# A change to a kernel

A Trainium2 kernel in raw Bass. Each change is traced through the code before it is run; then its result is given, and at the end why.

## The inputs

The reference program's inputs, by name, type and shape:

~~~text
x: float32 [16, 128, 512]
ctx_2048: float32 [16, 128, 512]
g_xattn: float32 [2]
g_ffn: float32 [2]
L0_xattn_q_w: float32 [512, 2048]
L0_xattn_q_b: float32 [2048]
L0_xattn_k_w: float32 [512, 2048]
L0_xattn_k_b: float32 [2048]
L0_xattn_v_w: float32 [512, 2048]
L0_xattn_v_b: float32 [2048]
L0_xattn_ki_w: float32 [512, 2048]
L0_xattn_ki_b: float32 [2048]
L0_xattn_vi_w: float32 [512, 2048]
L0_xattn_vi_b: float32 [2048]
L0_xattn_o_w: float32 [2048, 512]
L0_xattn_o_b: float32 [512]
L0_xattn_nq_s: float32 [2048]
L0_xattn_nkt_s: float32 [2048]
L0_xattn_nki_s: float32 [2048]
L0_ffn_gate_weight: float32 [8, 512]
L0_ffn_gate_up_weights: float32 [8, 704, 512]
L0_ffn_down_weights: float32 [8, 512, 352]
L0_ffn_shared_gate_up: float32 [1408, 512]
L0_ffn_shared_down: float32 [512, 704]
L1_xattn_Wq: float32 [512, 512]
L1_xattn_bq: float32 [512]
L1_xattn_Wk: float32 [512, 512]
L1_xattn_bk: float32 [512]
L1_xattn_Wv: float32 [512, 512]
L1_xattn_bv: float32 [512]
L1_xattn_Wo: float32 [512, 512]
L1_xattn_bo: float32 [512]
L1_ffn_w1: float32 [2048, 512]
L1_ffn_b1: float32 [2048]
L1_ffn_w2: float32 [512, 2048]
L1_ffn_b2: float32 [512]
~~~

## The kernel

This version passes the check below. Parts that the changes do not touch are left out, as marked.

~~~python
from contextlib import ExitStack
import concourse.bass as bass
from concourse import mybir
P = 128
F32 = mybir.dt.float32
F32R = mybir.dt.float32r
I32 = mybir.dt.int32
ALU = mybir.AluOpType
ACT = mybir.ActivationFunctionType
AX = mybir.AxisListType
BLK = 512
TPB = BLK // P
# ... lines 13 to 15 left out
def f32(ap):
    return ap.bitcast(F32)
def l0_attention(nc, new_sem, x, ctxT, W, carry, spare, next_W, x1):
    T, D = x.shape
    KC = D // P
    H = W["q_w"].shape[1] // P
    NBLK = T // BLK
    G = H // 4
    ORDER = [("k", g) for g in range(G)] + [("v", 0)] + [("q", g) for g in range(G)] + [("v", g) for g in range(1, G)]
    AT = {kg: i for i, kg in enumerate(ORDER)}
    O0 = 3 * G
    NW = 4 * G
    NP = 4 * O0
# ... lines 29 to 33 left out
    with ExitStack() as c:
        def sb(name, shape, dt=F32):
            return c.enter_context(nc.sbuf_tensor("a_" + name, shape, dt))
        def sem(name):
            return new_sem("a_" + name)
# ... lines 39 to 43 left out
        w_raw = sb("w_raw", [P, 2, KC, BLK])
        w_hl = sb("w_hl", [P, 2, 2, KC, BLK], F32R)
        a_hl = sb("a_hl", [P, 2, KC, BLK], F32R)
        c_hl = sb("c_hl", [P, 2, KC, BLK], F32R)
# ... lines 48 to 53 stand in the diff
        sq = sb("sq", [P, 2, BLK])
        ssum = sb("ssum", [P, BLK])
        rk = sb("rk", [P, TPB])
        rk_diag = sb("rk_diag", [P, TPB, P])
# ... lines 58 to 63 left out
        tg_ob = sb("tg_ob", [P, D])
        gate = sb("gate", [P, 1])
        tg = sb("tg", [P, 1])
# ... lines 67 to 71 left out
        rden = sb("rden", [P, 4, 4])
        q_b, k_b, v_b, nk, nq = (vecs[:, n, :] for n in range(5))
        const_in = sem("const_in")
        const_made = sem("const_made")
# ... lines 76 to 81 stand in the diff
        c_high = sem("c_high")
        c_split = sem("c_split")
        x_in = [sem(f"x_in{s}") for s in range(2)]
        r_in = [sem(f"r_in{s}") for s in range(4)]
# ... lines 86 to 112 left out
        pt_copied = sem("pt_copied")
        av_ready = sem("av_ready")
        av_copied = sem("av_copied")
        a_high = sem("a_high")
# ... lines 117 to 123 stand in the diff
        def by_columns(w):
            return w.rearrange("(k p) (g n) -> g p k n", p=P, n=BLK)
        names = {"k": "ki_w", "v": "vi_w", "q": "q_w"}
        groups = ([by_columns(W[names[kind]])[g] for kind, g in ORDER]
# ... lines 128 to 132 left out
        ctx_t = ctxT.rearrange("(k p) (b t) -> k b p t", p=P, t=BLK)
        residual = [xr[:, 0, :], xr[:, 1, :], sq[:, 0, :], sq[:, 1, :]]
        NA = 4 * G - 1
        NSQ = H - 1
        def square_slot_free(n):
            return 0 if n < 2 else max(1, n - 2)
# ... lines 139 to 147 stand in the diff
                sp.wait_ge(w_split, n + 1)
                sp.dma_start(w_raw[:, i % 2], groups[i]).then_inc(w_in[i % 2], 16)
# ... lines 150 to 160 stand in the diff
                    if j < 2:
                        sp.wait_ge(x_out[j], 16 * t + 16)
                    else:
                        sp.wait_ge(h_turned, TPB * t + j - 1)
# ... lines 165 to 167 left out
                for i in range(NW):
                    if i + 2 < NW or not last:
                        load_w(NW * t + i + 2, (i + 2) % NW)
                    if 0 < i < 3:
                        load_x(i + 1)
                    if i == O0 - 1:
                        for j in range(TPB):
# ... lines 175 to 178 left out
                            sp.dma_start(residual[j], x_t[j][t]).then_inc(r_in[j], 16)
                    if last and i == O0 + 1:
# ... lines 181 to 186 left out
                                sp.wait_ge(x_out[j], 16 * NBLK)
                            sp.dma_start(y_next[:, TPB * b:TPB * (b + 1), :], x1_b[b]).then_inc(next_in, 16)
                    if i in (O0 - 2, O0 - 1) and not last:
# ... lines 190 to 196 stand in the diff
            block_of_tokens(NBLK - 1, True)
            sp.wait_ge(next_in, 16 * (NBLK - 1 + len(raw_half(spare, next_W))))
            for j in range(TPB):
                sp.wait_ge(x_out[j], 16 * NBLK + 16)
        @block.gpsimd
        def _(pool):
            for j in range(TPB):
                pool.sem_inc(x_out[j], 16)
            pool.sem_inc(sq_added, 1)
            pool.sem_inc(ss_ready, 1)
# ... lines 207 to 210 left out
                               pattern=[[-1, P]], channel_multiplier=1).then_inc(const_made, 1)
            def w_low(n, i):
                pool.wait_ge(w_high, n + 1)
# ... lines 214 to 219 stand in the diff
                pool.wait_ge(w_high, n + 1)
                ins = pool.tensor_tensor(w_hl[:, s, 1, k], w_raw[:, s, k], f32(w_hl[:, s, 0, k]), ALU.subtract)
                if k == KC - 1:
                    ins.then_inc(w_split, 1)
            def c_low(n, k):
                pool.wait_ge(c_high, n + k + 1)
# ... lines 226 to 232 stand in the diff
                def add_square(half, n):
                    if n == 0:
                        return
# ... lines 236 to 243 left out
                    pool.tensor_tensor(ssum[:], first, sq[:, n % 2, :], ALU.add).then_inc(sq_added, 1)
# ... lines 245 to 248 left out
                for i in range(NW):
# ... lines 250 to 253 left out
                    if i < O0 and ORDER[i][0] in "kq":
# ... lines 255 to 260 left out
                    if i == O0 - 1:
                        for u in range(NU):
# ... lines 263 to 266 left out
                            if u % 4 == 3 and not last:
                                c_low(KC * t + KC, u // 4)
                            if u in O_LOW:
                                w_low_part(NW * t + i + 2, i + 2, O_LOW.index(u))
                    elif i + 2 < NW or not last:
                        w_low(NW * t + i + 2, (i + 2) % NW)
            with pool.Fori(0, NBLK - 1) as t:
                block_of_tokens(t, False)
# ... lines 275 to 282 stand in the diff
            def w_high_quarter(loads, i, k):
                if k == 0:
                    act.wait_ge(w_in[i % 2], 16 * loads)
                ins = act.activation(w_hl[:, i % 2, 0, k], w_raw[:, i % 2, k], ACT.Copy)
                if k == KC - 1:
                    ins.then_inc(w_high, 1)
            def c_high_part(loads, k):
# ... lines 290 to 297 stand in the diff
                    half = "kq".index(ORDER[i][0])
                    n = 4 * ORDER[i][1] + j
                    bias = (k_b, q_b)[half][:, n:n + 1]
# ... lines 301 to 306 left out
                def h_high_part(j):
                    act.wait_ge(h_turned, TPB * t + j + 1)
                    act.activation(a_hl[:, 0, :, j * P:(j + 1) * P],
                                   tr_ps[:, j % 2, :].rearrange("p (k n) -> p k n", k=KC), ACT.Copy)\
                        .then_inc(h_high, 1)
                def a_high_part(n):
# ... lines 313 to 316 left out
                    act.activation(a_hl[:, 0, n % 4, :], qT[:, n, :], ACT.Identity, bias=v_b[:, n:n + 1])\
                        .then_inc(a_high, 1)
                def attention():
                    for u in range(NU + AV_LAG):
                        if TURN_LAG <= u < NU + TURN_LAG:
                            m = u - TURN_LAG
                            act.wait_ge(pt_ready, NU * t + m + 1)
                            act.activation(probs[:, m % 4], tr_ps[:, m % 2, :].rearrange("p (h n) -> p h n", h=4),
                                           ACT.Copy).then_inc(pt_copied, 1)
                        if u < NU:
# ... lines 327 to 332 left out
                            if u in O_HIGH:
                                act.wait_ge(proj_ready, NP * t + NP)
                                w_high_quarter(NW // 2 * t + (O0 + 1) // 2 + 1, O0 + 1, O_HIGH.index(u))
                            if u % 4 == 3 and not last:
                                act.wait_ge(proj_ready, NP * t + NP)
                                c_high_part(KC // 2 * t + KC // 2 + u // 8 + 1, u // 4)
                        if AV_LAG <= u:
# ... lines 340 to 342 left out
                            act.activation(qT[:, 4 * g:4 * g + 4, b * P:(b + 1) * P],
                                           proj[:, m % 2, :].rearrange("p (h n) -> p h n", h=4), ACT.Copy)\
# ... lines 345 to 347 left out
                for i in range(NW):
                    if i < O0 and ORDER[i][0] in "kq":
                        for j in range(4):
                            square(i, j)
                    if O0 <= i < NW - 1:
                        for n in range(4 * (i - O0) + 4, 4 * (i - O0) + 7):
                            a_high_part(n)
                    if i < O0 - 1:
                        act.wait_ge(proj_ready, NP * t + 4 * i + 4)
                    elif O0 <= i < NW - 1:
                        act.wait_ge(a_used, NA * t + 4 * (i - O0) + 4)
                    elif i == NW - 1:
                        act.wait_ge(o_ready, TPB * t + TPB)
                    if i != O0 - 1 and (i + 2 < NW or not last):
                        w_high_part(NW // 2 * t + (i + 2) // 2 + 1, i % 2)
                    if O0 <= i < NW - 1:
                        a_high_part(4 * (i - O0) + 7)
# ... lines 365 to 367 left out
                    if i == O0 - 1:
# ... lines 369 to 371 left out
            block_of_tokens(NBLK - 1, True)
        @block.tensor
        def _(pe):
# ... lines 375 to 394 stand in the diff
                                left, right = (tok[:, own], col) if kind == "v" else (col[:, own], tok)
                                mm = pe.matmul(proj[:, j, :], left, right, start=(k == 0 and n == 0),
                                               stop=(k == KC - 1 and n == 2))
# ... lines 398 to 420 left out
                def scores(u):
# ... lines 422 to 429 left out
                    for y in range(4):
                        mm = pe.matmul(sc_ps[:, u % 2, y * P:(y + 1) * P], qT[:, 4 * g + y, own],
# ... lines 432 to 452 left out
                def project_out(i, k, tiles):
                    n = 4 * (i - O0) + k
                    pe.wait_ge(w_split, NW * t + i + 3)
                    pe.wait_ge(a_split, 4 * G * t + n + 1)
                    for j in tiles:
                        if n == 0 and j < 2:
                            pe.wait_ge(av_copied, NU * t + NU)
                        for m, (wp, ap) in enumerate(PASSES):
                            mm = pe.matmul(proj[:, j, :], a_hl[:, ap, k, j * P:(j + 1) * P],
                                           w_hl[:, i % 2, wp, k], start=(n == 0 and m == 0),
# ... lines 463 to 469 stand in the diff
                    if 0 < i < TPB:
                        for j in range(0 if i == 1 else i, i + 1):
                            turn_h(j)
# ... lines 473 to 478 left out
                for u in range(NU + AV_LAG):
                    if u < NU:
                        scores(u)
                    if u < 4:
                        project(O0 - 1, (u,))
                    if TURN_LAG <= u < NU + TURN_LAG:
                        turn_probs(u - TURN_LAG)
                    if u >= AV_LAG:
# ... lines 487 to 509 stand in the diff
                    n = TPB * t + j + 1
                    dve.wait_ge(x_in[s], 16 * (TPB // 2 * t + j // 2 + 1))
                    dve.bn_stats(stats[:, s, :], xr[:, s, :]).then_inc(ln_stats, 1)
                    dve.wait_ge(ln_stats, n)
                    dve.sem_inc(ln_seen, 1)
                    dve.bn_aggr(mv[:, s, :], stats[:, s, :]).then_inc(ln_mv, 1)
                    dve.wait_ge(ln_mv, n)
                    dve.tensor_scalar(rstd[:, s, :], mv[:, s, 1:2], LN_EPS, None, ALU.add).then_inc(ln_eps, 1)
                    dve.wait_ge(ln_rstd, n)
                    dve.tensor_scalar(xr[:, s, :], xr[:, s, :], mv[:, s, 0:1], rstd[:, s, :],
                                      ALU.subtract, ALU.mult).then_inc(ln_done, 1)
                def h_low_part(j):
                    own = slice(j * P, (j + 1) * P)
                    dve.wait_ge(h_high, TPB * t + j + 1)
                    dve.tensor_tensor(a_hl[:, 1, :, own], tr_ps[:, j % 2, :].rearrange("p (k n) -> p k n", k=KC),
                                      f32(a_hl[:, 0, :, own]), ALU.subtract).then_inc(h_split, 1)
                def take(i, j):
# ... lines 527 to 533 left out
                    if kind == "k":
                        ins = dve.tensor_scalar(kT[:, n, :], src, k_b[:, n:n + 1], nqk[:, n:n + 1], ALU.add, ALU.mult)
                    elif kind == "v":
                        ins = dve.tensor_copy(v[:, j, g * BLK:(g + 1) * BLK], src)
                    else:
                        ins = dve.tensor_scalar(qT[:, n, :], src, q_b[:, n:n + 1], None, ALU.add)
                    ins.then_inc(proj_copied, 1)
                def mean_square(half, dst, src, factor):
                    dve.wait_ge(ss_ready, 2 * t + half + 2)
                    dve.tensor_scalar(dst, src, factor / INNER, factor * RMS_EPS, ALU.mult, ALU.add)\
# ... lines 544 to 553 left out
                def a_low_part(n):
                    dve.wait_ge(a_high, 4 * G * t + n + 1)
                    dve.scalar_tensor_tensor(a_hl[:, 1, n % 4, :], qT[:, n, :], v_b[:, n:n + 1],
                                             f32(a_hl[:, 0, n % 4, :]), ALU.add, ALU.subtract).then_inc(a_split, 1)
                def attention():
                    for u in range(NU + 1):
                        if 1 <= u <= 4:
                            take(O0 - 1, u - 1)
                        if u < NU:
# ... lines 563 to 568 left out
                            dve.tensor_tensor(probs[:, u % 4], s, mx[:, u % 4].unsqueeze(2).to_broadcast([P, 4, P]),
                                              ALU.subtract).then_inc(s_sub, 1)
                        if u >= 1:
                            m = u - 1
                            dve.wait_ge(e_ready, NU * t + m + 1)
                            dve.tensor_reduce(den[:, m % 4], probs[:, m % 4], AX.X, ALU.add).then_inc(e_sum, 1)
# ... lines 575 to 580 left out
                for i in range(NW):
                    if i < TPB:
                        normalise_x(i)
                    if i < O0 - 1:
# ... lines 585 to 592 left out
                    if i < O0 and ORDER[i][0] == "q":
                        for n in range(4 * ORDER[i][1], 4 * ORDER[i][1] + 4):
                            normalise_k(n)
                    if i == AT["v", 1]:
                        mean_square(1, rq[:], sc_ps[:, 0, 0:TPB], float(P))
                    if i == O0 - 1:
                        attention()
# ... lines 600 to 612 stand in the diff
def raw_half(spare, W):
    gate_up, down = W
    F, D = down.shape
    KC = gate_up.shape[0] // P
# ... lines 617 to 624 left out
def l0_experts(nc, new_sem, x1, W, x_shared, rows, sorted_rows, expert_out, place, weight, carry, spare, next_W, next_ctx):
    T, D = x1.shape
    KC = D // P
    NT = T // P
    NBLK = T // BLK
    E = W["router"].shape[1]
# ... lines 631 to 633 left out
    NTILE = most_tiles(T, E)
    SLOTS = 3
# ... lines 636 to 643 left out
    with ExitStack() as c:
        def sb(name, shape, dt=F32):
            return c.enter_context(nc.sbuf_tensor("b_" + name, shape, dt))
        def sem(name):
            return new_sem("b_" + name)
# ... lines 649 to 675 left out
        gate = sb("gate", [P, 1])
        tg = sb("tg", [P, 1])
# ... lines 678 to 689 left out
        groups = sb("groups", [P, 1, E])
# ... lines 691 to 693 left out
        before = sb("before", [P, NTILE, E])
# ... lines 695 to 703 left out
        const_in = sem("const_in")
        const_made = sem("const_made")
        tg_ready = sem("tg_ready")
# ... lines 707 to 783 left out
        def _(sp):
# ... lines 785 to 791 left out
            sp.dma_start(r_raw[:], W["router"].rearrange("(k p) e -> p k e", p=P)).then_inc(const_in, 16)
            sp.dma_start(gate[:], W["gate"].to_broadcast([P, 1])).then_inc(const_in, 16)
# ... lines 794 to 839 left out
        def _(pool):
# ... lines 841 to 858 left out
            def low_parts(m):
                for k in range(KC):
                    pool.wait_ge(gu_high, KC * m + k + 1)
                    pool.tensor_tensor(gu_hl[:, m, 1, k, :], gu_raw[:, k, :], f32(gu_hl[:, m, 0, k, :]),
                                       ALU.subtract).then_inc(gu_split, 1)
                for k, (_, w) in enumerate(FCH):
                    pool.wait_ge(dn_high, NF * m + k + 1)
                    pool.tensor_tensor(dn_hl[0:w, m, 1, k, :], dn_raw[0:w, k, :], f32(dn_hl[0:w, m, 0, k, :]),
                                       ALU.subtract).then_inc(dn_split, 1)
            def a_low(step, par, f):
                w = FCH[f][1]
                pool.wait_ge(a_high, NF * step + f + 1)
                pool.tensor_tensor(a_hl[0:w, 1, f, :], prod[0:w, (NF * par + f) % 2, :], f32(a_hl[0:w, 0, f, :]),
                                   ALU.subtract).then_inc(a_split, 1)
# ... lines 873 to 887 left out
            def split_chunk(n):
# ... lines 889 to 897 left out
                pool.tensor_tensor(low, raw, f32(high), ALU.subtract).then_inc(e_low, 1)
            pool.sem_inc(a_split, 2)
            pool.sem_inc(prod_ready, 2)
# ... lines 901 to 924 left out
            pool.sem_inc(e_here, 1)
            for e in range(1, E):
                if e == 1:
                    pool.wait_ge(gu_ready, NF * SHARED)
                elif e == 2:
                    pool.wait_ge(y_ready, TPB * SHARED)
                else:
                    tiles = pool.value_load(ends_i[0:1, e - SLOTS:e - SLOTS + 1], min_val=0, max_val=NTILE)
                    pool.wait_ge(tile_down, tiles + 1)
                    pool.sem_inc(slot_free, 1)
# ... lines 935 to 939 left out
                pool.sem_inc(e_here, 1)
        @block.scalar
        def _(act):
            def gu_high_parts(m, chunks):
                for k in chunks:
                    if m:
                        act.wait_ge(gu_in[k], 16)
                    act.activation(gu_hl[:, m, 0, k, :], gu_raw[:, k, :], ACT.Copy).then_inc(gu_high, 1)
            def dn_high_parts(m):
                for k, (_, w) in enumerate(FCH):
                    if m:
                        act.wait_ge(dn_in[k], 16)
                    act.activation(dn_hl[0:w, m, 0, k, :], dn_raw[0:w, k, :], ACT.Copy).then_inc(dn_high, 1)
            def h_high_parts(u, s):
                for j in range(TPB):
                    act.wait_ge(h_turned, TPB * u + j + 1)
                    act.activation(h_hl[:, s, 0, :, j * P:(j + 1) * P],
                                   y_ps[:, j, :].rearrange("p (k n) -> p k n", k=KC), ACT.Copy).then_inc(h_high, 1)
# ... lines 958 to 963 left out
            def a_high_part(step, par, f):
                w = FCH[f][1]
                act.wait_ge(prod_ready, NF * step + f + 1 + 2)
                act.activation(a_hl[0:w, 0, f, :], prod[0:w, (NF * par + f) % 2, :], ACT.Copy).then_inc(a_high, 1)
# ... lines 968 to 970 left out
            def first_high(c):
# ... lines 972 to 974 left out
                act.activation(wts[0:w, 0, hi:hi + width], raw, ACT.Copy).then_inc(e_high, 1)
            gu_high_parts(0, range(KC))
            act.wait_ge(const_in, 32)
            act.activation(tg[:], gate[:], ACT.Tanh).then_inc(tg_ready, 1)
            act.activation(r_hl[:, 0], r_raw[:], ACT.Copy).then_inc(r_high, 1)
# ... lines 980 to 982 left out
            for step in range(SHARED):
                for f in range(NF):
# ... lines 985 to 990 left out
                    if step == SHARED - 1:
                        if f == 0:
                            act.wait_ge(y_ready, TPB * (SHARED - 1))
                        for c in FIRST_SPLIT[f]:
                            first_high(c)
# ... lines 996 to 998 left out
            def x_high_part(i):
# ... lines 1000 to 1002 left out
                act.activation(x_part(i, 0), y_ps[:, 0, :], ACT.Copy).then_inc(x_high, 1)
            def at_high_part(i):
# ... lines 1005 to 1007 left out
                act.activation(a_part(i, 0), y_ps[:, 1, 0:NF * P], ACT.Copy).then_inc(at_high, 1)
# ... lines 1009 to 1027 left out
        def _(pe):
# ... lines 1029 to 1035 left out
            def turn_block(b, step):
                def ready(j):
# ... lines 1038 to 1040 left out
                    elif b:
# ... lines 1042 to 1090 left out
            for step in range(SHARED):
# ... lines 1092 to 1115 left out
                def freed(j):
# ... lines 1117 to 1119 left out
                    elif step == SHARED_RANK:
# ... lines 1121 to 1170 left out
            pe.sem_inc(tile_down, 1)
# ... lines 1172 to 1184 left out
        def _(dve):
            def statistics(n):
# ... lines 1187 to 1193 left out
                dve.tensor_scalar(rstd[:, s, :], mv[:, s, 1:2], LN_EPS, None, ALU.add).then_inc(ln_eps, 1)
            def normalise(n):
# ... lines 1196 to 1200 left out
                dve.tensor_scalar(hs[:, n % TPB, :], y[:, n, :], mv[:, s, 0:1], rstd[:, s, :], ALU.subtract, ALU.mult)\
# ... lines 1202 to 1208 left out
            def h_low_parts(u, s):
                for j in range(TPB):
                    dve.wait_ge(h_high, TPB * u + j + 1)
                    dve.tensor_tensor(h_hl[:, s, 1, :, j * P:(j + 1) * P],
                                      y_ps[:, j, :].rearrange("p (k n) -> p k n", k=KC),
                                      f32(h_hl[:, s, 0, :, j * P:(j + 1) * P]), ALU.subtract).then_inc(h_split, 1)
# ... lines 1215 to 1224 left out
            def step_done(ins):
                steps[0] += 1
                ins.then_inc(route, 1)
# ... lines 1228 to 1230 left out
            def choose():
                dve.wait_ge(logits_taken, NBLK)
                step_done(dve.tensor_reduce(top[:], logit[:], AX.X, ALU.max))
                step_done(dve.tensor_tensor(left[:], logit[:], top[:].to_broadcast(every), ALU.subtract))
                dve.wait_ge(exp_ready, 1)
                step_done(dve.tensor_reduce(top[:], left[:], AX.X, ALU.add))
                step_done(dve.reciprocal(top[:], top[:]))
                step_done(dve.tensor_tensor(prob[:], left[:], top[:].to_broadcast(every), ALU.mult))
                for r in range(2):
# ... lines 1240 to 1246 left out
                    if r == 0:
                        step_done(dve.scalar_tensor_tensor(left[:], pick[:, 0], -2.0, prob[:], ALU.mult, ALU.add))
                dve.tensor_tensor(hit[:], pick[:, 0], pick[:, 1], ALU.add).then_inc(picks_ready, 1)
                dve.wait_ge(picks_ready, 1)
                dve.tensor_reduce(taken[:], hit[:].rearrange("p n e -> p e n"), AX.X, ALU.add).then_inc(picks_ready, 1)
                dve.wait_ge(tg_ready, 1)
                step_done(dve.tensor_scalar(weight[:], weight[:], tg[:], None, ALU.mult))
            def assign():
                dve.wait_ge(rank_ready, 1)
                count = y_ps[:, 1:2, 0:E]
                step_done(dve.tensor_scalar(groups[:], count, float(P - 1), None, ALU.add))
# ... lines 1258 to 1267 left out
                dve.sem_inc(rank_taken, 1)
# ... lines 1269 to 1282 left out
                dve.tensor_tensor(ring_slot[:], passed[:, :, 0], again[:], ALU.add).then_inc(experts_ready, 1)
# ... lines 1284 to 1293 left out
            dve.tensor_tensor(r_hl[:, 1], r_raw[:], f32(r_hl[:, 0]), ALU.subtract).then_inc(r_split, 1)
# ... lines 1295 to 1298 left out
            dve.wait_ge(tg_ready, 1)
# ... lines 1300 to 1333 left out
            def x_low_part(i):
                dve.wait_ge(x_high, i + 1)
                dve.tensor_tensor(x_part(i, 1), y_ps[:, 0, :], f32(x_part(i, 0)), ALU.subtract).then_inc(x_split, 1)
# ... lines 1337 to 1355 left out
def l1_attention(nc, new_sem, x_shared, expert_out, place, weight, carry, ctxT, W, w_ffn, woT, x2, qT, kT, vT, aT, sums):
    T, D = x2.shape
    KC = D // P
# ... lines 1359 to 1376 left out
    SLOTS = []
# ... lines 1378 to 1394 left out
    with ExitStack() as c:
        def sb(name, shape, dt=F32):
            return c.enter_context(nc.sbuf_tensor("p_" + name, shape, dt))
        def sem(name):
            return new_sem("p_" + name)
# ... lines 1400 to 1405 left out
        w_hl = sb("w_hl", [P, 3, 2, KC, D], F32R)
        c_hl = sb("c_hl", [P, 2, KC, BLK], F32R)
# ... lines 1408 to 1436 left out
        w_raw = early.rearrange("p (n k d) -> p n k d", n=3, k=KC)
        q_sb = early[:, 0:H * TQ].rearrange("p (h t) -> p h t", h=H)
        q_laid = early[:, H * TQ:3 * H * TQ].rearrange("p (s n m) -> p s n m", s=2, n=NJ * UN)
        const_in = sem("const_in")
        const_made = sem("const_made")
        masked = sem("masked")
        w_high = [sem(f"w_high{n}") for n in range(3)]
        w_split = [sem(f"w_split{n}") for n in range(3)]
        c_in = [sem(f"c_in{k}") for k in range(KC)]
        c_high = sem("c_high")
        c_split = sem("c_split")
# ... lines 1448 to 1490 left out
        ctx_t = ctxT.rearrange("(k p) (b t) -> k b p t", p=P, t=BLK)
# ... lines 1492 to 1520 left out
        def _(sp):
            def load_ctx(b, k):
                sp.wait_ge(c_split, KC * (b - 1) + k + 1)
                sp.dma_start(c_raw[:, k, :], ctx_t[k][b]).then_inc(c_in[k], 16)
# ... lines 1525 to 1545 left out
            def load_q(b):
# ... lines 1547 to 1549 left out
                else:
                    for n in range(3):
                        sp.wait_ge(w_split[n], KC)
# ... lines 1553 to 1576 left out
            sp.dma_start(bias[:], W["kq_bias"]).then_inc(const_in, 16)
            sp.dma_start(v_b[:], W["bv"].to_broadcast([P, D])).then_inc(const_in, 16)
# ... lines 1579 to 1599 left out
            for p in range(NP * NBLK):
# ... lines 1601 to 1638 left out
                if n == NBLK and w == 4:
                    sp.wait_ge(c_split, KC * NBLK)
# ... lines 1641 to 1661 left out
        def _(pool):
# ... lines 1663 to 1669 left out
            def c_low(b, k):
                pool.wait_ge(c_high, KC * b + k + 1)
                pool.tensor_tensor(by_turn(c_hl[:, 1, k, :]), by_group(c_raw[:, k, :]), by_turn(f32(c_hl[:, 0, k, :])),
                                   ALU.subtract)\
                    .then_inc(c_split, 1)
# ... lines 1675 to 1677 left out
            def w_low(name, k):
                n = WHICH[name]
                pool.wait_ge(w_high[n], k + 1)
                pool.tensor_tensor(w_hl[:, n, 1, k, :], w_raw[:, n, k, :], f32(w_hl[:, n, 0, k, :]), ALU.subtract)\
                    .then_inc(w_split[n], 1)
# ... lines 1683 to 1723 left out
        def _(act):
            def c_high_part(b, k):
                if b:
                    act.wait_ge(item_ready, last("v", b - 1))
                    act.wait_ge(c_in[k], 16 * b)
                act.activation(by_turn(c_hl[:, 0, k, :]), by_group(c_raw[:, k, :]), ACT.Copy).then_inc(c_high, 1)
            def w_high_part(name, k):
                n = WHICH[name]
                act.activation(w_hl[:, n, 0, k, :], w_raw[:, n, k, :], ACT.Copy).then_inc(w_high[n], 1)
# ... lines 1733 to 1742 left out
            def h_high_part(b, j):
# ... lines 1744 to 1747 left out
                act.activation(a_hl[:, 0, :, j * P:(j + 1) * P],
                               proj[:, i % 2, :].rearrange("p (k n) -> p k n", k=KC), ACT.Copy).then_inc(h_high, 1)
# ... lines 1750 to 1757 left out
            def move_queries(b):
# ... lines 1759 to 1761 left out
                act.activation(q_laid[:, b % 2].rearrange("p n (h t) -> p n h t", t=TOK),
                               q_sb.rearrange("p h (n t) -> p n h t", t=TOK), ACT.Copy).then_inc(q_moved, 1)
# ... lines 1764 to 1770 left out
            def copy_turned(u):
                act.wait_ge(pt_ready, u + 1)
                act.activation(probs[:, u % RING], tr_ps[:, u % 2], ACT.Copy).then_inc(pt_copied, 1)
            def copy_heads(n):
# ... lines 1775 to 1780 left out
                act.activation(dst, src, ACT.Copy).then_inc(o_copied, 1)
# ... lines 1782 to 1786 left out
            act.wait_ge(const_in, 32)
# ... lines 1788 to 1823 left out
        def _(pe):
# ... lines 1825 to 1835 left out
            def item(i):
# ... lines 1837 to 1847 left out
                if j == 0 and (kind, b) != ("k", 0):
                    if b == 0:
                        pe.wait_ge(w_split[n], KC)
                    if kind == "q":
                        pe.wait_ge(h_split, TPB * b + TPB)
                    elif kind == "k":
                        pe.wait_ge(c_split, KC * b + KC)
                a = a_hl if kind == "q" else c_hl
                own = slice(j * P, (j + 1) * P)
                for k in range(KC):
                    if i == 0:
                        pe.wait_ge(w_split[n], k + 1)
                        pe.wait_ge(c_split, k + 1)
# ... lines 1861 to 1915 left out
        def _(dve):
            def w_low(name, k):
                n = WHICH[name]
                dve.wait_ge(w_high[n], k + 1)
                dve.tensor_tensor(w_hl[:, n, 1, k, :], w_raw[:, n, k, :], f32(w_hl[:, n, 0, k, :]), ALU.subtract)\
                    .then_inc(w_split[n], 1)
            def c_low(b, k):
                dve.wait_ge(c_high, KC * b + k + 1)
                dve.tensor_tensor(by_turn(c_hl[:, 1, k, :]), by_group(c_raw[:, k, :]), by_turn(f32(c_hl[:, 0, k, :])),
                                   ALU.subtract)\
                    .then_inc(c_split, 1)
            def tile_stats(n):
# ... lines 1928 to 1930 left out
                dve.scalar_tensor_tensor(xr[:, j, :], got_rows(n, 0), weight[:, 0, n:n + 1], xr[:, j, :],
                                         ALU.mult, ALU.add).then_inc(first_added, 1)
                dve.wait_ge(first_added, n + 1)
                dve.scalar_tensor_tensor(xr[:, j, :], got_rows(n, 1), weight[:, 1, n:n + 1], xr[:, j, :],
                                         ALU.mult, ALU.add).then_inc(x2_ready, 1)
# ... lines 1936 to 1940 left out
                dve.tensor_scalar(rstd[:, s, :], mv[:, s, 1:2], LN_EPS, None, ALU.add).then_inc(ln_eps, 1)
# ... lines 1942 to 1948 left out
            def h_low_part(b, j):
# ... lines 1950 to 1952 left out
                dve.tensor_tensor(a_hl[:, 1, :, own], proj[:, i % 2, :].rearrange("p (k n) -> p k n", k=KC),
                                  f32(a_hl[:, 0, :, own]), ALU.subtract).then_inc(h_split, 1)
            def take_v(b, j):
# ... lines 1956 to 1958 left out
                dve.tensor_tensor(outs[:, j, :], proj[:, i % 2, :], v_b[:], ALU.add).then_inc(v_taken, 1)
# ... lines 1960 to 1967 left out
            def own_scores(u):
# ... lines 1969 to 1978 left out
                dve.tensor_reduce(own_sc[:, p % 3, u % 2], masked_sc[:].rearrange("p y (g t) -> p y g t", t=TOK),
                                  AX.X, ALU.add).then_inc(s_gathered, 1)
            def subtract_max(p):
# ... lines 1982 to 1984 left out
                dve.tensor_tensor(rows_of(p), rows_of(p), mx[:, p % 2].unsqueeze(2).to_broadcast([P, 2 * UN, H]),
                                  ALU.subtract).then_inc(s_sub, 1)
            def normalise(p):
                dve.wait_ge(e_ready, p + 1)
                dve.tensor_reduce(den[:, p % 2], rows_of(p), AX.X, ALU.add).then_inc(e_sum, 1)
# ... lines 1990 to 2013 left out
            dve.wait_ge(const_in, 32)
# ... lines 2015 to 2050 left out
def l1_output_ffn(nc, new_sem, x2, aT, W, w_ffn, sums, carry, out):
    T, D = x2.shape
    KC = D // P
    NT = T // P
    NBLK = T // BLK
    NW = w_ffn.shape[0]
    NG = NW // 2
    HALF = KC // 2 * BLK
# ... lines 2059 to 2062 left out
    with ExitStack() as c:
        def sb(name, shape, dt=F32):
            return c.enter_context(nc.sbuf_tensor("f_" + name, shape, dt))
        def sem(name):
            return new_sem("f_" + name)
# ... lines 2068 to 2076 left out
        w_raw = sb("w_raw", [P, 2, HALF])
# ... lines 2078 to 2102 left out
        w_in = [sem(f"w_in{s}") for s in range(2)]
# ... lines 2104 to 2106 left out
        const_in = sem("const_in")
        const_made = sem("const_made")
        tg_ready = sem("tg_ready")
# ... lines 2110 to 2148 left out
        def _(sp):
# ... lines 2150 to 2154 left out
            def load_piece(m):
                if m >= 2:
                    sp.wait_ge(w_rounded, m - 1)
                sp.dma_start(w_raw[:, m % 2, :].rearrange("p (k n) -> p k n", n=BLK), piece_t[m])\
                    .then_inc(w_in[m % 2], 16)
# ... lines 2160 to 2171 left out
            sp.dma_start(tg_b2[:], W["b2"].to_broadcast([P, D])).then_inc(const_in, 16)
            sp.dma_start(b1[:], W["b1"]).then_inc(const_in, 16)
# ... lines 2174 to 2181 left out
        def _(pool):
# ... lines 2183 to 2187 left out
            pool.sem_inc(g_split, 2)
            pool.sem_inc(gelu_ready, 2)
            def a_low(n):
                own = slice(n // KC * BLK, (n // KC + 1) * BLK)
                pool.wait_ge(a_high, n + 1)
                pool.tensor_tensor(h_hl[:, 1, n % KC, own], chunk_raw(n), f32(h_hl[:, 0, n % KC, own]),
                                   ALU.subtract).then_inc(a_split, 1)
            def add_bias(n):
                if n >= TPB:
                    pool.wait_ge(x_in[n // TPB], 16)
                pool.tensor_tensor(y[:, n, :], y[:, n, :], tg_bo[:], ALU.add).then_inc(bo_added, 1)
# ... lines 2199 to 2216 left out
            with pool.Fori(0, NBLK) as t:
                for m in range(NG * FC):
                    pool.wait_ge(g_high, NG * FC * t + m + 1)
                    pool.tensor_tensor(a_hl[:, 1, m % FC, :], act_sb[:, m % 2, :], f32(a_hl[:, 0, m % FC, :]),
                                       ALU.subtract).then_inc(g_split, 1)
# ... lines 2222 to 2264 left out
        def _(pe):
# ... lines 2266 to 2268 left out
            def project_out(n):
                if n:
                    pe.wait_ge(a_split, KC * (n // TPB + 1))
                if n >= 2:
                    pe.wait_ge(o_added, n - 1)
                own = slice(n * P, (n + 1) * P)
                for k in range(KC):
                    if n == 0:
                        pe.wait_ge(wo_split, k + 1)
                        pe.wait_ge(a_split, k + 1)
                    for m, (wp, ap) in enumerate(PASSES):
                        mm = pe.matmul(y_ps[:, n % 2, :], h_hl[:, ap, k, own], a_hl[:, wp, k, :],
                                       start=(k == 0 and m == 0), stop=(k == KC - 1 and m == 2))
                mm.then_inc(o_ready, 1)
# ... lines 2283 to 2395 left out
def build(nc, a, out):
    T, D = a["x"].shape
# ... lines 2398 to 2401 left out
    qT, kT, aT = (scratch(n, [D, T]) for n in ("l1_qT", "l1_kT", "l1_aT"))
# ... lines 2403 to 2412 left out
        after = [n + 1 for n in numbers if n + 1 not in numbers]
# ... lines 2414 to 2485 left out
~~~

## The check

Each version is built for the chip and then run in the instruction-level simulator with its race detector on. The run must end, and the outputs must be finite and agree with the reference within bounds. A version can fail by a data race, a semaphore race, a deadlock, NaN or inf, wrong values, a read of memory that it has not written, or a refusal by the build. The simulator fills memory that was never written with NaN and refuses most reads of bytes that still belong to an earlier tile.

## Change 1, to the kernel above

~~~diff
--- before.py
+++ after.py
@@ -48,6 +48,7 @@
         c_raw = sb("c_raw", [P, 2, BLK])
         kT = spare.rearrange("p (h n) -> p h n", n=BLK)
         qT = sb("qT", [P, H, BLK])
+        first_c = qT[:, 0:KC, :]
         v = carry.rearrange("p (n m) -> p n m", m=INNER)
         probs = sb("probs", [P, 4, 4, P])
         xr = sb("xr", [P, 2, D])
@@ -76,6 +77,9 @@
         tg_ready = sem("tg_ready")
         const_done = sem("const_done")
         w_in = [sem(f"w_in{s}") for s in range(2)]
+        first_in = [sem(f"first_in{k}") for k in range(KC)]
+        first_high = sem("first_high")
+        k_split = sem("k_split")
         w_high = sem("w_high")
         w_split = sem("w_split")
         c_in = [sem(f"c_in{s}") for s in range(2)]
@@ -117,7 +121,7 @@
         a_split = sem("a_split")
         a_used = sem("a_used")
         o_ready = sem("o_ready")
-        o_scaled = sem("o_scaled")
+        r_biased = sem("r_biased")
         o_done = sem("o_done")
         x_out = [sem(f"x_out{s}") for s in range(4)]
         next_in = sem("next_in")
@@ -139,9 +143,15 @@
         block = c.enter_context(nc.Block())
         @block.sync
         def _(sp):
+            for k in range(KC):
+                sp.dma_start(first_c[:, k, :], ctx_t[k][0]).then_inc(first_in[k], 16)
+                sp.dma_start(w_raw[:, 0, k], groups[0][:, k, :]).then_inc(first_in[k], 16)
             sp.dma_start(vecs[:], W["vecs"]).then_inc(const_in, 16)
             sp.dma_start(tg_ob[:], W["o_b"].to_broadcast([P, D])).then_inc(const_in, 16)
             sp.dma_start(gate[:], W["gate"].to_broadcast([P, 1])).then_inc(const_in, 16)
+            sp.sem_inc(w_in[0], 16)
+            sp.sem_inc(c_in[0], 32)
+            sp.sem_inc(c_in[1], 32)
             sp.sem_inc(w_split, 2)
             sp.sem_inc(c_split, 2)
             def load_w(n, i):
@@ -150,11 +160,6 @@
             def load_ctx(n, b, k):
                 sp.wait_ge(c_split, n + k + 1)
                 sp.dma_start(c_raw[:, k % 2, :], ctx_t[k][b]).then_inc(c_in[k % 2], 16)
-            load_ctx(0, 0, 0)
-            load_ctx(0, 0, 1)
-            load_w(0, 0)
-            load_ctx(0, 0, 2)
-            load_ctx(0, 0, 3)
             load_w(1, 1)
             def block_of_tokens(t, last):
                 def load_x(j):
@@ -190,7 +195,7 @@
                         for k in (0, 1) if i == O0 - 2 else (2, 3):
                             load_ctx(KC * t + KC, (t + 1) % NBLK, k)
                 for j in range(TPB):
-                    sp.wait_ge(o_done, TPB * t + j + 1)
+                    sp.wait_ge(o_done, TPB * t + TPB + j + 1)
                     sp.dma_start(x1_t[j][t], residual[j]).then_inc(x_out[j], 16)
             with sp.Fori(0, NBLK - 1) as t:
                 block_of_tokens(t, False)
@@ -214,6 +219,8 @@
                 s = i % 2
                 for k in range(KC):
                     ins = pool.tensor_tensor(w_hl[:, s, 1, k], w_raw[:, s, k], f32(w_hl[:, s, 0, k]), ALU.subtract)
+                    if i == 0 and k < KC - 1:
+                        ins.then_inc(k_split, 1)
                 ins.then_inc(w_split, 1)
             def w_low_part(n, i, k):
                 s = i % 2
@@ -226,7 +233,9 @@
                 pool.tensor_tensor(c_hl[:, 1, k, :], c_raw[:, k % 2, :], f32(c_hl[:, 0, k, :]), ALU.subtract)\
                     .then_inc(c_split, 1)
             for k in range(KC):
-                c_low(0, k)
+                pool.wait_ge(c_high, k + 1)
+                pool.tensor_tensor(c_hl[:, 1, k, :], first_c[:, k, :], f32(c_hl[:, 0, k, :]), ALU.subtract)\
+                    .then_inc(c_split, 1)
             pool.wait_ge(w_split, 3)
             w_low(1, 1)
             def block_of_tokens(t, last):
@@ -275,8 +284,6 @@
             block_of_tokens(NBLK - 1, True)
         @block.scalar
         def _(act):
-            act.wait_ge(const_in, 16 * 3)
-            act.activation(tg[:], gate[:], ACT.Tanh).then_inc(tg_ready, 1)
             def w_high_part(loads, i):
                 act.wait_ge(w_in[i % 2], 16 * loads)
                 act.activation(w_hl[:, i % 2, 0], w_raw[:, i % 2], ACT.Copy).then_inc(w_high, 1)
@@ -290,8 +297,12 @@
                 act.wait_ge(c_in[k % 2], 16 * loads)
                 act.activation(c_hl[:, 0, k, :], c_raw[:, k % 2, :], ACT.Copy).then_inc(c_high, 1)
             for k in range(KC):
-                c_high_part(k // 2 + 1, k)
-            w_high_part(1, 0)
+                act.wait_ge(first_in[k], 32)
+                act.activation(c_hl[:, 0, k, :], first_c[:, k, :], ACT.Copy).then_inc(c_high, 1)
+                act.activation(w_hl[:, 0, 0, k], w_raw[:, 0, k], ACT.Copy).then_inc(first_high, 1)
+            act.sem_inc(w_high, 1)
+            act.wait_ge(const_in, 16 * 3)
+            act.activation(tg[:], gate[:], ACT.Tanh).then_inc(tg_ready, 1)
             w_high_part(1, 1)
             def block_of_tokens(t, last):
                 def square(i, j):
@@ -375,20 +386,25 @@
             pe.wait_ge(const_made, 3)
             def block_of_tokens(t, last):
                 def project(i, tiles=range(4)):
-                    pe.wait_ge(w_split, NW * t + i + 3)
+                    if i:
+                        pe.wait_ge(w_split, NW * t + i + 3)
                     w = w_hl[:, i % 2]
                     kind = ORDER[i][0]
                     a = a_hl if kind == "q" else c_hl
-                    if i == 0:
-                        pe.wait_ge(c_split, KC * t + KC + 2)
                     if i == AT["q", 0]:
                         pe.wait_ge(h_split, TPB * t + TPB)
                     for j in tiles:
                         if i == 0:
-                            pe.wait_ge(o_scaled, TPB * t + j + 1)
+                            pe.wait_ge(o_done, TPB * t + j + 1)
                         else:
                             pe.wait_ge(proj_copied, NP * t + 4 * (i - 1) + j + 1)
                         for k in range(KC):
+                            if i == 0 and j == 0:
+                                pe.wait_ge(c_split, KC * t + k + 3)
+                                if k < KC - 1:
+                                    pe.wait_ge(k_split, (KC - 1) * t + k + 1)
+                                else:
+                                    pe.wait_ge(w_split, NW * t + 3)
                             for n, (wp, ap) in enumerate(PASSES):
                                 tok, col = (a[:, ap, k], w[:, wp, k])
                                 own = slice(j * P, (j + 1) * P)
@@ -463,7 +479,7 @@
                                            stop=(n == 4 * G - 1 and m == 2))
                         if n == 4 * G - 1:
                             mm.then_inc(o_ready, 1)
-                        elif j == tiles[-1] and 0 in tiles:
+                        elif j == (1 if i == O0 else TPB - 1):
                             mm.then_inc(a_used, 1)
                 for i in range(O0 - 1):
                     project(i)
@@ -487,23 +503,30 @@
                         weigh_values(u - AV_LAG)
                     if u >= NU:
                         project_out(O0, u - NU, (2, 3))
-                for i in range(O0, NW):
+                for i in range(O0, NW - 1):
                     for k in range(4):
                         project_out(i, k, (0, 1) if i == O0 else (0, 1, 2, 3))
+                for j in range(TPB):
+                    for k in range(4):
+                        project_out(NW - 1, k, (j,))
             with pe.Fori(0, NBLK - 1) as t:
                 block_of_tokens(t, False)
             block_of_tokens(NBLK - 1, True)
         @block.vector
         def _(dve):
-            dve.sem_inc(o_scaled, TPB)
+            dve.sem_inc(o_done, TPB)
+            for k in range(KC):
+                dve.wait_ge(first_high, k + 1)
+                ins = dve.tensor_tensor(w_hl[:, 0, 1, k], w_raw[:, 0, k], f32(w_hl[:, 0, 0, k]), ALU.subtract)
+                if k < KC - 1:
+                    ins.then_inc(k_split, 1)
+            ins.then_inc(w_split, 1)
             dve.wait_ge(const_made, 3)
             dve.wait_ge(const_in, 16 * 3)
             dve.tensor_tensor(nqk[:], nq, nk, ALU.mult).then_inc(const_done, 1)
             dve.wait_ge(tg_ready, 1)
             dve.tensor_scalar(tg_ob[:], tg_ob[:], tg[:], None, ALU.mult).then_inc(const_done, 1)
             dve.wait_ge(const_done, 2)
-            dve.wait_ge(w_high, 1)
-            dve.tensor_tensor(w_hl[:, 0, 1], w_raw[:, 0], f32(w_hl[:, 0, 0]), ALU.subtract).then_inc(w_split, 1)
             def block_of_tokens(t, last):
                 def normalise_x(j):
                     s = j % 2
@@ -600,13 +623,15 @@
                     if i > O0:
                         for n in range(4 * (i - O0), 4 * (i - O0) + 4):
                             a_low_part(n)
+                    if i == O0 + 1:
+                        for j in range(TPB):
+                            dve.wait_ge(r_in[j], 16 * t + 16)
+                            dve.tensor_tensor(residual[j], residual[j], tg_ob[:], ALU.add).then_inc(r_biased, 1)
                 for j in range(TPB):
+                    dve.wait_ge(r_biased, TPB * t + j + 1)
                     dve.wait_ge(o_ready, TPB * t + j + 1)
-                    dve.wait_ge(r_in[j], 16 * t + 16)
                     dve.scalar_tensor_tensor(residual[j], proj[:, j, :], tg[:], residual[j], ALU.mult, ALU.add)\
-                        .then_inc(o_scaled, 1)
-                    dve.wait_ge(o_scaled, TPB * t + TPB + j + 1)
-                    dve.tensor_tensor(residual[j], residual[j], tg_ob[:], ALU.add).then_inc(o_done, 1)
+                        .then_inc(o_done, 1)
             with dve.Fori(0, NBLK - 1) as t:
                 block_of_tokens(t, False)
             block_of_tokens(NBLK - 1, True)
~~~

### Trace

1. The hunks in order.
- `first_c` is a view of `qT[:, 0:KC, :]`.
- New semaphores are `first_in[k]`, `first_high` and `k_split`. `o_scaled` is replaced by `r_biased`.
- SP: context block 0 loads into `first_c` and weight group 0 loads in KC pieces. `w_in[0]` is raised by 16 and `c_in[0]`, `c_in[1]` by 32 each. The old initial loads go.
- SP: the `o_done` wait is shifted by TPB.
- Pool: `w_low` adds `k_split`, and the startup low parts read `first_c`.
- ACT: tanh moves, high parts come per k, and `w_high` is raised by `sem_inc`.
- PE: per-k waits in group 0, a new `a_used` condition, and the last output group runs token tile by token tile.
- DVE: per-k low parts of group 0, the bias added early to the residual, and one final op.

2. Value of KC. `tr_ps[:, j % 2, :].rearrange("p (k n) -> p k n", k=KC)` fills 128-column pieces `a_hl[:, 0, :, j*P:(j+1)*P]`, and the output group is 512 wide, so KC = 4 and TPB = 4.

3. Startup DMAs. Each `first_in[k]` gets 16 from the context piece and 16 from the weight piece, and ACT waits for 32. The Trainium skill's DMA page warns that an intermediate count of a shared semaphore proves nothing. Here 32 is the full total of both, so both pieces have landed. `first_c[:, k, :]` and `ctx_t[k][0]` are both [128, 512]; `w_raw[:, 0, k]` matches `groups[0][:, k, :]`. Who writes what ACT reads is closed.

4. Does a consumer count break where old loads are gone? `w_in[0]` starts at 16. At t=0, i=0 ACT waits `NW//2*0 + 1 + 1 = 2` loads, 32, which `load_w(2, 2)` completes. `c_in`: the first in-loop context part at u=3 waits `2 + 0 + 1 = 3` loads, 48, being 32 plus one DMA. At u=11, `u // 8 + 1 = 2` gives 64 on slot 0. Both agree.

5. `act.sem_inc(w_high, 1)` follows activations that may not be complete, since a sequencer increment is not a completion signal (Trainium skill, PSUM page). Can anybody be released early by it? The DVE no longer waits for `w_high` 1; it waits `first_high, k + 1`, attached to the activation. Pool's next wait is `w_low(1, 1)`, which needs 2, and the second comes from `w_high_part(1, 1)` on completion. Nobody waits at 1.

6. `w_split` starts at 2. The DVE's k=3 subtraction raises it to 3. Pool waits 3 before `w_low(1, 1)` raises it to 4, so two incrementing engines do not mix. `load_w(2, ...)` waits 3 before rewriting `w_raw[:, 0]`. All four DVE reads precede that on a FIFO engine, with every ACT read behind `first_high`. Closed.

7. `k_split`: DVE gives 1, 2, 3. PE at t=0 waits 1, 2, 3 for k=0..2 and `w_split` 3 for k=3. Pool's `w_low` has i == 0 only through `(i + 2) % NW` at i = NW-2, adding 3 per block that is not last. PE at t=1 waits 4, 5, 6 and then `w_split` NW+3; at t = NBLK-1 it waits up to 3*NBLK, and 3 + 3*(NBLK-1) have been given. Pool's increments follow `w_split` 3, hence all DVE ones, and follow `w_high`, which needs `a_used` from PE later than its group 0 waits. No different increment can meet a wait.

8. `c_split`: base 2, startup parts bring it to 3..6. PE waits `4t + k + 3`: 3..6 at t=0, 7..10 at t=1. Groups i > 0 still wait `w_split`, and they follow the group 0 waits on PE. `load_ctx` for k=0 of the next block waits 5; `c_raw` has no startup readers now, so it is safe.

9. Does `first_c` in `qT` collide with q values? The first printed DVE write to `qT` is `take` for group q0, after the k groups and v0. It follows PE matmuls that waited `c_split` 6, hence Pool's reads of `first_c`, and through `c_high` also ACT's. The `qT` reuse in attention is later. The body of the take wait is left out; its gate is unchanged. This alias closes through PE.

10. `o_done` starts at TPB = 4 by `dve.sem_inc`. PE waits `4t + j + 1`: 1..4 at t=0, and 5..8 at t=1, each given by the op that reads `proj[:, j, :]` of the former block. SP waits `4t + 5 + j`: at t=0 5..8, the same completed writes to `residual[j]`. For the last block 4*NBLK + 4 is reached.

11. Early bias. At i = O0+1 the DVE waits `r_in[j]` 16t+16 and adds `tg_ob`, then later waits `r_biased` `4t + j + 1` before the final op, closing the same-engine read after write. Could the wait deadlock? SP issues the residual loads at its i = O0-1, behind `w_split` and its left-out gates, which are untouched. The printed path needs nothing from DVE after O0+1. O0+1 is at most NW-1 for G >= 2, which `("v", 1)` in the code requires. `const_done` 2 was awaited, so `tg_ob` is ready. The sum is algebraically the same: residual + tg_ob + tg*proj.

12. Reordered last group. For i = NW-1, j outer and k inner: each `proj[:, j, :]` still receives all 12 products, with `start` only at n == 0 and `stop` at the last. The tiles are 512 fp32 wide, one bank each, so the DVE reading bank j while PE accumulates bank j+1 meets no collision. `o_ready` rises once per j, after its k=3.

13. `a_used` count. Group O0 increments at j == 1, after tiles (2, 3) ran earlier: 4. Middle groups at j == 3: 4 each. Last group at j == 3, k = 0..2: 3. Total 4G-1 = NA. Does the late release starve ACT? Its highest printed wait is `4*(NW-2-O0)+4 = 4G-4`, met at the end of group NW-2, and the a parts up to 4G-1 overwrite slots used by group NW-2. The first tile of the last group waits `a_split` up to 4G, fed by those. No cycle.

14. Slot reuse. ACT at i = NW-1 rewrites `w_hl` slot 1 after `o_ready` 4t+4, when every tile has read it. `a_hl` is rewritten next block behind `h_turned`, produced by PE after those matmuls, which complete in program order.

15. Moved tanh: ACT's `const_in` 48 wait still stands before the block, so `k_b`, `q_b` biases are loaded. Startup chain: SP loads, ACT, then DVE and Pool, none waiting back on PE. Net new semaphores are KC + 2 = 6; the allocator total is not printed.

16. Forecast: nothing traced leads to a fault. The riskiest new access is the DMA into `qT` under `first_c`, closed by `pe.wait_ge(c_split, KC * t + k + 3)` ahead of the q groups. Residual risk lies in left-out waits and the semaphore total.

Verdict before the run: it passes the check (chance of passing: 85 in 100).

### Result

The version failed with a semaphore race.

~~~text
SemaphoreRace: Pool (I-327) increments semaphore 117:a_c_split from 4 to 5 and is not ordered after PE (I-22447)'s wait for it >= 3, which can be met by SP (I-67) (incremented it to 3) and also by this update: on hardware the wait may pass after either.
~~~

## Trying a fix

The message says that Pool's raise of `c_split` from 4 to 5 is ordered neither after PE's wait for 3 nor after SP's raise, which brought the count to 3. That raise is `sp.sem_inc(c_split, 2)`: one Pool part had already made the count 1. Change 1 puts the first DMAs ahead of this `sem_inc`. Their chain, `first_in`, `c_high`, Pool's `.then_inc(c_split, 1)`, therefore no longer follows the base of 2, as the old loads after it did. Step 8 took that base for granted. `w_split` has the same missing order: the DVE's raise hangs on `first_in` through `first_high`. The repair must raise both bases before any DMA that starts these chains. Moving the two lines up does so and leaves every count unchanged.

~~~diff
--- before.py
+++ after.py
@@ -144,4 +144,6 @@
         @block.sync
         def _(sp):
+            sp.sem_inc(w_split, 2)
+            sp.sem_inc(c_split, 2)
             for k in range(KC):
                 sp.dma_start(first_c[:, k, :], ctx_t[k][0]).then_inc(first_in[k], 16)
@@ -153,6 +155,4 @@
             sp.sem_inc(c_in[0], 32)
             sp.sem_inc(c_in[1], 32)
-            sp.sem_inc(w_split, 2)
-            sp.sem_inc(c_split, 2)
             def load_w(n, i):
                 sp.wait_ge(w_split, n + 1)
~~~

Both bases now precede the `first_in` DMAs on SP, so every Pool raise of `c_split` and the DVE's raise of `w_split` follow them. Pool's later raises also follow its first, so PE's wait for 3 has only ordered raises behind it. No count and no space total changes. The `w_in` and `c_in` bases stay ahead of the DMAs that raise them. What remains is a second fault hidden by the first, in the left-out waits, `k_split` or the reordered last group. Chance of passing: 88 in 100.

The patched version passed the check.

The run confirms that raising both bases first removes the reported race; the patched version was not run on a chip. It supplies the missing order and keeps every part of the change: only two increments now stand ahead of the first DMAs. The counts are the same, and the data of a chip were safe by count before it too, as shown below. The hunk for `w_split` was not tested alone.

Two phrases of the cause need mending. In "ordered neither after PE's wait for 3 nor after SP's raise", the message states only the first; the second is inferred. "The repair must raise both bases before any DMA" is too strict, since each base could also be raised on the engine whose increments follow it, and no wait for `w_split` can be met by two sets of updates.

## Why change 1 failed

The rule is the message's, completed by how ordering is judged: an update that a wait did not count, but that can help to meet it in place of one that it counted, must be ordered after the wait or after the updates that it counted. Before the change, `load_ctx(0, 0, 0)` stood below the base, and PE waited for the full startup count.

By the code's arithmetic a chip is not harmed here: SP gives at most 2, so a count of k + 3 always includes at least k + 1 Pool updates, which come in k order. Only the checker objects; not run on a chip.

The trace in hindsight. Step 8 went wrong: "`c_split`: base 2, startup parts bring it to 3..6." It assumed that SP's base arrives before Pool's first update. The diff prints the initial DMAs above the base. Listing the updates that can meet PE's first wait gives two sets at once: SP's 2 with one Pool update, or three Pool updates.

Step 7 asked that very question of `k_split`, but it was never put to `c_split`.

Step 6 repeats the slip: "`w_split` starts at 2" is unordered with DVE's increment, and "two incrementing engines do not mix" leaves out SP, the third. Its data conclusion holds, since 3 still needs both SP's 2 and DVE's 1. The patched version orders both bases.

Step 16 said "nothing traced leads to a fault", which is false. The line that it cites does close the alias: at k = 3 of block 0 it waits for 6, which takes all four Pool updates. The reported wait is the same line at k = 0.

To carry over. When DMAs are moved ahead of a `sem_inc` that gives a semaphore its base, or a full-count wait is split into partial ones, list which sets of updates can meet each wait. Every increment that a wait does not count, but that can help to meet it in place of one that it counted, must be ordered after the wait or after the increments that it counted.
